# A change to a kernel

A Trainium2 kernel in raw Bass. Each change is traced through the code before it is run; then its result is given, and at the end why.

## The inputs

The reference program's inputs, by name, type and shape:

~~~text
x: float32 [4, 512, 128]
ctx_1024: float32 [4, 77, 128]
itok_BxS_0_255: int32 [4, 512]
mask_BxSxS2_if1: int32 [4, 512, 77]
mask_BxS2_bk0: bool [4, 77]
mask_SxS2_bk1: bool [512, 77]
L0_xattn_Wq: float32 [128, 128]
L0_xattn_bq: float32 [128]
L0_xattn_Wk: float32 [128, 128]
L0_xattn_bk: float32 [128]
L0_xattn_Wv: float32 [128, 128]
L0_xattn_bv: float32 [128]
L0_ffn_ln_g: float32 [128]
L0_ffn_ln_b: float32 [128]
L0_ffn_attn_w: float32 [128, 128]
L0_ffn_attn_b: float32 [128]
L0_ffn_gate_w: float32 [128, 8]
L0_ffn_w1: float32 [8, 128, 512]
L0_ffn_b1: float32 [8, 512]
L0_ffn_w2: float32 [8, 512, 128]
L0_ffn_b2: float32 [8, 128]
L0_ffn_next_w: float32 [128, 128]
L0_ffn_next_b: float32 [128]
L1_xattn_Wqkv: float32 [128, 384]
L1_xattn_bqkv: float32 [384]
L1_xattn_Wo: float32 [128, 128]
L1_xattn_bo: float32 [128]
L1_ffn_gate_w: float32 [8, 128]
L1_ffn_gate_proj_w: float32 [8, 256, 128]
L1_ffn_up_proj_w: float32 [8, 256, 128]
L1_ffn_down_proj_w: float32 [8, 128, 256]
L2_xattn_Wq: float32 [128, 128]
L2_xattn_bq: float32 [128]
L2_xattn_Wk: float32 [128, 128]
L2_xattn_bk: float32 [128]
L2_xattn_Wv: float32 [128, 128]
L2_xattn_bv: float32 [128]
L2_xattn_Wo: float32 [128, 128]
L2_xattn_bo: float32 [128]
L2_ffn_weight_q: int8 [128, 128]
L2_ffn_weight_scale: float32 [128]
L2_ffn_bias: float32 [128]
L3_xattn_Wqkv: float32 [4, 384, 128]
L3_xattn_bqkv: float32 [4, 384]
L3_xattn_Wo: float32 [4, 128, 128]
L3_xattn_bo: float32 [4, 128]
L3_xattn_Wq_c: float32 [4, 128, 128]
L3_xattn_Wkv_c: float32 [4, 256, 128]
L3_xattn_Wo_c: float32 [4, 128, 128]
L3_xattn_Wg: float32 [4, 512, 128]
L3_xattn_Wu: float32 [4, 512, 128]
L3_xattn_Wd: float32 [4, 128, 512]
L3_xattn_n1: float32 [4, 128]
L3_xattn_n2: float32 [4, 128]
L3_xattn_n3: float32 [4, 128]
L3_xattn_nf: float32 [128]
L3_ffn_router_w: float32 [128, 8]
L3_ffn_router_b: float32 [8]
L3_ffn_expert_w: float32 [8, 128, 128]
L3_ffn_expert_b: float32 [8, 128]
~~~

## The kernel

This version passes the check below. Parts that the changes do not touch are left out, as marked.

~~~python
import numpy as np
import concourse.bass as bass
from concourse import mybir
from contextlib import ExitStack
from itertools import zip_longest
P = 128
B, S, D = 4, 512, 128
NI = S // P
NT = B * NI
SC = 77
SK = SC + SC % 2
MASK_W = (SC + 3) // 4
# ... lines 13 to 25 left out
SLOTS = E8 * ES
SPARE = 2 * B * S
# ... lines 28 to 48 left out
class Table:
# ... lines 50 to 61 left out
    def step(self, name, by, events):
        n = self.count[name] = self.count.get(name, 0) + by
        for ev in events:
            self.value.setdefault(ev, {})[name] = n
            if ev[0] == "free" and ev[1] in self.slots:
                ring, at = self.slots[ev[1]]
                if ev[1] in self.full[ring]:
                    self.full[ring].remove(ev[1])
                    self.idle[ring].append(at)
        return n
    def slot(self, ring, tile):
        if tile not in self.slots:
            if not self.idle[ring]:
                self.idle[ring].append(self.slots[self.full[ring].pop(0)][1])
            at = self.idle[ring].pop(0)
            self.earlier[tile] = self.holds.get((ring, at))
            self.holds[ring, at] = tile
            self.slots[tile] = ring, at
            self.full[ring].append(tile)
        return self.slots[tile][1]
    def freed(self, ring, tile):
        self.slot(ring, tile)
        return ("free", self.earlier[tile]) if self.earlier[tile] else None
class Marks:
# ... lines 86 to 88 left out
    def made(self, name, *events):
        name = f"{self.engine}_{name}"
        self.latest = (name, self.table.step(name, 1, events))
        return self.table.sem(name), 1
    def landed(self, name, *events):
        self.table.step(name, 16, events)
        return self.table.sem(name), 16
    def own(self):
        return {self.latest[0]: self.latest[1]} if self.latest else {}
    def need(self, *events):
        out = {}
        for ev in events:
            if ev is None:
                continue
            for name, n in (ev if isinstance(ev, dict) else self.table.value.get(ev, {})).items():
                if self.known.get(name, 0) < n:
                    out[name] = max(n, out.get(name, 0))
        self.known.update(out)
        return [(self.table.sem(name), n) for name, n in out.items()]
class Rehearsal:
    def then_inc(self, *a):
        return self
# ... lines 111 to 136 left out
    dict(dh=8, stream="y", v=3 * l + 1, masked="l3", alibi=False, proj=True, bias_o=False, rms=True, first=True)
    for l in range(NL)
]
LOAD_AFTER = {0: 2, 1: 3, 2: 4, 3: 5, 4: 6, 5: 7}
MASK_AFTER = {"l0": None, "l1": 0, "l3": 3}
def context_steps(n, b):
    return [[("kv_project", n, b)], [("kv_cut", n, b)], [("kv_spread", n, b, 0)], [("kv_spread", n, b, 2)]]
AHEAD = 3
CLEARS = 9
def cross_steps(n):
    u = UNITS[n]
# ... lines 148 to 157 stand in the diff
            project, split, *spread = context_steps(n, b)
            return in_rows(*zip((0, 2, 4, 7), sum([project, split] + spread, [])), (1, ("turn", "u", n, b)),
                           (5, query[0][0]), (9, query[1][0]))
        s = [[("stats", "u", n, b)]] if u["first"] else []
        first = [[("apply", "u", n, b)], [], [], [("turn", "u", n, b)]] if u["first"] else []
        if (n, b) == (0, 0):
            return s + beside(first, [[("alive", "l0")]] + context_steps(n, b)[:2]) + query + context_steps(n, b)[2:]
        return s + beside(context_steps(n, b), first) + query
    def scores(b):
        s = [[("q_turn", n, b, 0)] + ([("bias_u", n, b)] if u["bias_o"] else [])]
# ... lines 168 to 193 left out
    def finish(b):
        s = [[("o_out", "u", n, b, 1)], [("o_turn", "u", n, b, 1)], [("o_norm", "u", n, b, 1)], []]
        if n == 2:
            return s + [[("out_turn", "u", n, b)], [("out_project", "u", n, b)], [("unit_end", n, b), ("stats", "g1", 0, b)],
                        [("apply", "g1", 0, b)], [("turn", "g1", 0, b)], [("gate", b)]]
# ... lines 199 to 201 left out
    def route(b):
        return in_rows((1, ("choose", b, 0)), (2, ("choose", b, 1)), (6, ("choose", b, 2)), (7, ("rank", b)),
                       (8, ("place", b)), *[(9 + i, ("scatter", b, i)) for i in range(NI)])
    def quantised(b):
        quantise = [("quantise", b, k) for k in range(3)]
        if b > 1:
            return [[[]]] * b + [
                in_rows((3, ("stats", "f2", 0, b)), (5, ("apply", "f2", 0, b)), *zip((7, 9, 11), quantise)),
                in_rows((1, ("turn", "f2", 0, b)), (3, ("f2_matmul", b)), (6, ("stats", "in", 0, b)), (10, ("apply", "in", 0, b)))]
        head = [[("stats", "f2", 0, b)], [("apply", "f2", 0, b)] + quantise]
        tail = [[], [], [("turn", "f2", 0, b)], [("f2_matmul", b)], [("stats", "in", 0, b)], [("apply", "in", 0, b)]]
        if b:
            return [head, tail]
        tail += [[("stats", "s", 0, b), ("variance", "s", 0, b)], [("apply", "s", 0, b)], [], [("turn", "s", 0, b)],
                 [("qkv", 0, b, 0)], [("qkv", 0, b, 1), ("bias_o", 0)]]
        return [head, tail, [[("rotate", 0, b, k)] for k in range(6)] + [[("cut_q", 0, b)], [("cut_k", 0, b)]]]
    if n == 3:
        items = [[prepare(b), scores(b), attend(b)] for b in range(B)]
        items[1][1] = beside(items[1][1], [[("clear", k)] for k in range(CLEARS)])
# ... lines 221 to 224 left out
    after = (lambda b: [route(b)]) if n == 2 else (lambda b: [])
# ... lines 226 to 228 left out
def in_rows(*placed):
    rows = [[] for _ in range(SELF_ROWS)]
# ... lines 231 to 233 left out
def self_steps(l):
    def normalise(b):
        return in_rows((6, ("stats", "s", l, b)), (8, ("variance", "s", l, b)), (12, ("apply", "s", l, b)))
    def project_in(b):
        return in_rows((0, ("turn", "s", l, b)), (4, ("qkv", l, b, 0)), (8, ("qkv", l, b, 1)))
    def rotate(b, *rows):
        return in_rows(*[(row, ("rotate", l, b, k)) for k, row in rows])
    def prepare(b, g):
        if (l, b, g) == (0, 0, 0):
            return in_rows((11, ("qk_turn", l, b, g)))
        if (l, b) == (0, 0) and g < 3:
            return beside(in_rows((8, ("qk_turn", l, b, g))),
                          in_rows((0, ("stats", "s", l, 1)), (2, ("variance", "s", l, 1)), (4, ("apply", "s", l, 1)),
                                  (8, ("turn", "s", l, 1)), (10, ("qkv", l, 1, 0)), (12, ("qkv", l, 1, 1)))
                          if g == 1 else rotate(1, *[(k, 3 * k) for k in range(5)]))
        if b == 0 and l:
            return beside(in_rows((8, ("qk_turn", l, b, g))),
                          [in_rows((4, ("turn", "s", l, 1)), (10, ("qkv", l, 1, 0))),
# ... lines 252 to 283 left out
    begin = in_rows((0, ("stats", "s", l, 0)), (0, ("variance", "s", l, 0)), (2, ("apply", "s", l, 0)), (4, ("turn", "s", l, 0)),
                    (6, ("qkv", l, 0, 0)), (8, ("qkv", l, 0, 1)), (9, ("bias_o", l)))
    turned = beside(rotate(0, *[(k, k // 2) for k in range(6)]), in_rows((3, ("cut_q", l, 0)), (3, ("cut_k", l, 0))),
                    in_rows((5, ("stats", "s", l, 1)), (5, ("variance", "s", l, 1)), (9, ("apply", "s", l, 1))))
# ... lines 288 to 358 left out
def build(nc, io):
# ... lines 360 to 363 left out
    with ExitStack() as ctx:
        T = Table(nc, ctx)
# ... lines 366 to 370 left out
        A = sb("A", [P, 8192])
# ... lines 372 to 378 left out
        v_self = bufs("v_self", 3, lambda n: (A[:, 1536 * n + 2048:1536 * n + 3584] if n < 2 else sb("v_third", [P, 1536])[:, :])
# ... lines 380 to 389 left out
        prob = bufs("prob", 6, lambda n: sb(f"prob{n}", [P, 2 * S]))
# ... lines 391 to 426 left out
        slots_in, slots_out = (nc.dram_tensor(name, (SLOTS + SPARE, D), F32) for name in ("slots_in", "slots_out"))
# ... lines 428 to 431 left out
        share = flat[:, 0:2 * NT].rearrange("p (k t) -> p k t", k=2)
        slot = flat[:, 2 * NT:4 * NT].bitcast(I32).rearrange("p (k t) -> p k t", k=2)
# ... lines 434 to 502 left out
        def sync(e):
            m = Marks(T, "sp")
            need, landed = m.need, m.landed
            def unit(n):
# ... lines 507 to 509 left out
                e.dma_start(buf[:, 0:U_BQ], io["unit_w"][n]).then_inc(*landed(f"load_unit{n}"))
                e.dma_start(buf[:, U_BQ:U_W], io["unit_rows"][n].partition_broadcast(P)).then_inc(
                    *landed(f"load_unit{n}", ("unit", n)))
            def attention_weights(l):
# ... lines 514 to 516 left out
                e.dma_start(att_w[:, 0:L_BQKV], io["att_w"][l]).then_inc(*landed(f"load_att{l}"))
                e.dma_start(att_w[:, L_BQKV:L_ATT], io["att_rows"][l].partition_broadcast(P)).then_inc(
                    *landed(f"load_att{l}", ("att_w", l)))
            def ffn_weights(l):
# ... lines 521 to 523 left out
                e.dma_start(ffn_w[:, :], io["ffn_w"][l]).then_inc(*landed(f"load_ffn{l}", ("ffn_w", l)))
            e.dma_start(cst[:, :], io["consts"]).then_inc(*landed("load_const", ("const",)))
# ... lines 526 to 529 left out
            for dst, src in ((ctxT[:, :, :], io["ctxT"]), (ub[:, :, :], io["unit_b"])):
                e.dma_start(dst, src).then_inc(*landed("load_context", ("context",)))
# ... lines 532 to 536 left out
            for dst, src in ((vec[:, :], io["vecs"]), (mats[:, :], io["mats"]), (rows[:, :], io["rows"].partition_broadcast(P)),
                             (expert_b[:, :], io["expert_b"]), (wq8_words[:, :], io["wq8"])):
                e.dma_start(dst, src).then_inc(*landed("load_small", ("small",)))
            unit(1)
            e.dma_start(w1, io["w1"]).then_inc(*landed("load_experts0"))
            e.dma_start(w2, io["w2"]).then_inc(*landed("load_experts0", ("experts0",)))
# ... lines 543 to 548 left out
            def f0_hidden(b, i):
                if (b, i) == (0, 0):
# ... lines 551 to 555 left out
                    e.dma_start(slots_out[SLOTS:SLOTS + SPARE, :].rearrange("(p c) d -> p c d", p=P),
                                blank.unsqueeze(1).broadcast_to([P, SPARE // P, D])).then_inc(*landed("clear_spare", ("slots_blank",)))
            def f0_down(b):
                if b == B - 1:
                    for w in need(("f0_down", b)):
                        e.wait_ge(*w)
                    for dst, name in ((gate1, "gate1"), (up1, "up1"), (down1, "down1")):
                        e.dma_start(dst, io[name]).then_inc(*landed("load_experts1", ("experts1",)))
            def mask_load():
# ... lines 565 to 567 left out
                e.dma_start(am_w, io["attn_mask"].rearrange("(i p) k -> p i k", p=P)).then_inc(*landed("load_masks1"))
                e.dma_start(pm_w, io["pad_mask"].partition_broadcast(P)).then_inc(*landed("load_masks1", ("masks1",)))
# ... lines 570 to 575 left out
            def fetch(n, b, g, hp):
                tile, name = ("masked_q", n, b, g, hp), UNITS[n]["masked"]
                at = T.slot("masked_q", tile)
                to, sem, q = masked_q[at], f"fetch{at}", q_g[T.slot("q_g", ("q_g", n, b, g // 2))][:, g % 2, :]
                for w in need(T.freed("masked_q", tile), ("q_filled", n, b, g), ("mask_k", name)):
                    e.wait_ge(*w)
                if 2 * g + hp < AHEAD:
                    e.dma_start(to[HR:MASKED, :, :].bitcast(F32), mask_rows[name][:, b, :].unsqueeze(1).broadcast_to([SC, 2, S])).then_inc(
                        *landed(sem))
                for ii in range(2):
                    r = HR * (2 * hp + ii)
                    e.dma_start(to[0:HR, ii, :].bitcast(F32), q[r:r + HR, :].bitcast(F32)).then_inc(*landed(sem, *([tile] if ii else [])))
            def fetch_keys(n, b, half):
                tile = ("masked_k", n, b, half)
                at = T.slot("masked_k", tile)
# ... lines 591 to 596 left out
            def extras():
                for w in need(("values", 2, B - 1, G - 1)):
                    e.wait_ge(*w)
                e.dma_start(k_extra, io["k_extra"]).then_inc(*landed("load_extras", ("extras",)))
            def slots_of(x8, dram):
                return dram[ES * x8:ES * x8 + ES, :].rearrange("(p c) d -> p (c d)", p=P)
            def slots_in_(x8):
                for w in need(*[("scattered", b) for b in range(B)], T.freed("prob", ("xs", x8))):
                    e.wait_ge(*w)
                e.dma_start(prob[T.slot("prob", ("xs", x8))][:, 0:ES], slots_of(x8, slots_in)).then_inc(
                    *landed(f"load_slots{x8}", ("xs", x8)))
# ... lines 608 to 612 left out
            def masks3(k):
                if k == 0:
# ... lines 615 to 617 left out
                    e.dma_start(seg_i, io["seg"]).then_inc(*landed("load_segments", ("segments",)))
            def out_project(kind, k, b):
                if kind == "s" and b == B - 1 and k + 1 < NL:
                    attention_weights(k + 1)
                elif kind == "s" and b == B - 1:
# ... lines 623 to 625 left out
                    e.dma_start(att_w[:, 0:E8 * D], io["expert_w"]).then_inc(*landed("load_experts3", ("experts3",)))
# ... lines 627 to 645 left out
        def tensor(e):
# ... lines 647 to 653 left out
            def mask_turn(name):
                for b in range(B):
# ... lines 656 to 661 left out
                    i_mm.then_inc(*made("turn", tile))
            def turn(kind, k, b):
                tile = ("turn", kind, k, b)
# ... lines 665 to 672 left out
                i_mm.then_inc(*made("turn", tile, *ends))
# ... lines 674 to 692 left out
            def turn_queries(out, qt, g):
                h = HG * g
                for i in range(NI):
                    i_mm = mm(out[:, P * i:P * i + P], qt[:, i, h:h + HG, :].rearrange("p h r -> p (h r)"), ident,
                              turn=True)
# ... lines 698 to 747 left out
            def values(n, b, g):
# ... lines 749 to 760 left out
                i_mm.then_inc(*made("values", ("values", n, b, g), ("free", ("prob", n, b, g, 0)),
                                    ("free", ("prob", n, b, g, 1)), *([tile] if g % 2 else [])))
# ... lines 763 to 805 left out
            def f0_down(b):
# ... lines 807 to 815 left out
                i_mm.then_inc(*made("f0", tile, *(("free", held) for _, held in f0_hidden_tiles(b))))
# ... lines 817 to 844 left out
            def f1_turn(x8):
# ... lines 846 to 851 left out
                i_mm.then_inc(*made("turn", tile, ("free", held)))
# ... lines 853 to 937 left out
            def self_values(l, b, g, j):
                tile = ("o", "s", l, b, g // 2)
                a, vs = acc[T.slot("acc", tile)], v_self[T.slot("v_self", ("vs", l, b))]
                first, last = (g % 2, j) == (0, 0), (g % 2, j) == (1, NI - 1)
# ... lines 942 to 945 left out
                (_, pitch), at_key = self_tile(min(j, 2)), 2 * P if j == 3 else 0
                for i in range(HG):
# ... lines 948 to 953 left out
                    p = prob[T.slot("prob", pb)][:, at1:at1 + S - P * j]
                    at0 = head_at(g, i)
                    i_mm = mm(a[HR * i:HR * i + HR, P * j:S], vs[:, j, at0:at0 + HR], p, start=(g % 2, j) == (0, 0),
                              stop=last)
                if last:
                    ends += [tile] + ([("free", ("vs", l, b))] if g == G - 1 else [])
# ... lines 960 to 967 left out
            def f3_down(l, b, i):
# ... lines 969 to 976 left out
                if i == NI - 1:
                    ends = [("free", ("ffn_w", l))] if b == B - 1 else []
                    i_mm.then_inc(*made("f3_down", tile, *[("free", held) for _, held in f3_hidden_tiles(l, b)], *ends))
# ... lines 980 to 987 left out
            def m_turn(b):
# ... lines 989 to 993 left out
                for i in range(NI):
                    i_mm = mm(a[0:E8, P * i:P * i + P], hot1[:, i, :], ident, turn=True)
# ... lines 996 to 1024 left out
            do = dict(mask_turn=mask_turn, turn=turn, kv_project=kv_project, q_project=q_project, q_turn=q_turn,
# ... lines 1026 to 1031 left out
            for kind, *at in ORDER:
                if kind in do:
                    do[kind](*at)
                yield
        def vector(e):
# ... lines 1037 to 1053 left out
            for n in range(8):
                e.tensor_scalar(ubs[:, n, :], ub[:, n, :], const("kscale4" if n in (1, 2) else "kscale8"), None,
                                ALU.mult).then_inc(*made("begin", ("begun", "dve")))
            yield
            def find_alive(name):
                if name == "l0":
                    for w in need(own(), ("begun", "pool"), ("mask",)):
                        e.wait_ge(*w)
                    e.tensor_scalar(bias_q[:, :, 0:SC], mask_raw, 0.0, NEG, ALU.is_equal, ALU.mult).then_inc(
                        *made("mask", ("mask_q", "l0"), ("free", raw0)))
                after = {"l0": None, "l1": ("q_alive", 0, B - 1), "l3": ("q_alive", 2, B - 1)}[name]
                for w in need(own(), after):
                    e.wait_ge(*w)
                e.tensor_reduce(alive[:, :], bias_q[:, :, 0:SC], AX.X, ALU.max).then_inc(*made("mask"))
                for w in need(own()):
# ... lines 1069 to 1075 stand in the diff
                mo = moments[T.slot("moments", ("moments", kind, k, b))]
                st = mo[:, 0:6 * NI].rearrange("p (i c) -> p i c", i=NI)
                for w in need(own(), ready):
                    e.wait_ge(*w)
                for i in range(NI):
                    e.bn_stats(st[:, i, :], src[:, i, :]).then_inc(*made("stats"))
                if kind != "s":
                    variance(kind, k, b)
            def moments_of(kind, k, b, i):
                stream, *_ = norm_of(kind, k, b)
                mo = moments[T.slot("moments", ("moments", kind, k, b))]
                for w in need(own()):
                    e.wait_ge(*w)
                e.bn_stats(mo[:, 6 * i:6 * i + 6], tiles(streams[stream], b)[:, i, :]).then_inc(*made("stats"))
            def variance(kind, k, b):
                _, _, eps, rms, _ = norm_of(kind, k, b)
# ... lines 1092 to 1097 left out
                for i in range(NI):
                    e.bn_aggr(mv[:, i, :], st[:, i, :]).then_inc(*made("stats"))
# ... lines 1100 to 1102 left out
                if rms:
                    e.tensor_tensor(ve, mean, mean, ALU.mult).then_inc(*made("stats"))
                    for w in need(own()):
                        e.wait_ge(*w)
                    e.scalar_tensor_tensor(out=ve, in0=ve, scalar=eps, in1=var, op0=ALU.add, op1=ALU.add).then_inc(
                        *made("stats", ("variance", kind, k, b)))
                else:
                    e.tensor_scalar(ve, var, eps, None, ALU.add).then_inc(*made("stats", ("variance", kind, k, b)))
            def apply(kind, k, b):
# ... lines 1112 to 1127 left out
                for i in range(NI):
                    if rms:
                        i_op = e.tensor_scalar(dst[:, i, :], src[:, i, :], r[:, i:i + 1], None, ALU.mult)
                    else:
                        i_op = e.tensor_scalar(dst[:, i, :], src[:, i, :], mv[:, i, 0:1], r[:, i:i + 1], ALU.subtract,
                                               ALU.mult)
                    i_op.then_inc(*made("apply", *((("applied", kind, k, b), *ends,
                                                    ("free", ("rstd", kind, k, b)),
                                                    ("free", ("moments", kind, k, b))) if i == NI - 1 else ())))
            def kv_project(n, b):
# ... lines 1138 to 1142 left out
                e.scalar_tensor_tensor(out=whole, in0=s[:, 0:G * SK].rearrange("p (g k) -> p g k", g=G),
                                       scalar=const("kscale4" if u["dh"] == 4 else "kscale8"),
                                       in1=ubs[:, n, :].unsqueeze(2).broadcast_to([P, G, SK]), op0=ALU.mult,
                                       op1=ALU.add).then_inc(*made("kv"))
# ... lines 1147 to 1151 left out
                e.tensor_tensor(heads_of(vx[0:SC, b, :])[:, :, :, 0:dh], pv, bv, ALU.add).then_inc(
                    *made("kv", ("free", ("kv_project", n, b))))
            def kv_cut(n, b):
# ... lines 1155 to 1157 left out
                if UNITS[n]["alibi"]:
                    e.tensor_tensor(whole, whole, k_extra, ALU.add).then_inc(*made("kv"))
# ... lines 1160 to 1164 left out
                e.tensor_scalar(whole, whole, const("pick")[:, 0:1], None, ALU.mult).then_inc(*made("kv"))
            def kv_spread(n, b, i0):
# ... lines 1167 to 1169 left out
                for i in (i0, i0 + 1):
                    r = slice(HR * i, HR * i + HR)
                    e.scalar_tensor_tensor(out=kx[r, i, :, SK * b:SK * b + SK], in0=high[r],
                                           scalar=const("pick")[r, 1:2], in1=whole[r], op0=ALU.mult,
                                           op1=ALU.add).then_inc(*made("kv", *([("kv", n, b)] if i == HG - 1 else [])))
            def q_project(n, b):
# ... lines 1176 to 1179 left out
                e.tensor_tensor(qkv[:, :, 0:D], by_tile(s[:, 0:S]),
                                wt[:, U_BQ:U_BQ + D].unsqueeze(1).broadcast_to([P, NI, D]), ALU.add).then_inc(
# ... lines 1182 to 1213 left out
            def o_norm(kind, k, b, g):
# ... lines 1215 to 1225 left out
                e.tensor_tensor(out, v[:, :, :, 0:dh], rc.unsqueeze(3).broadcast_to([P, NI, 2 * HG, dh]),
                                ALU.mult).then_inc(*made("o", ("o_norm", kind, k, b, g), ("free", tile)))
            def out_project(kind, k, b):
# ... lines 1229 to 1236 left out
                e.tensor_tensor(dst, by_tile(s[:, 0:S]), dst, ALU.add).then_inc(
                    *made("out", ("free", ("out_project", kind, k, b)),
                          ("added", kind, k, b) if biased else (stream, v + 1, b)))
            def f0_attn(b):
# ... lines 1241 to 1247 left out
                e.scalar_tensor_tensor(out=hT[:, b, :], in0=s[:, 0:S], scalar=vec[:, V_ATTB:V_ATTB + 1],
                                       in1=t[:, 0:S], op0=ALU.add, op1=ALU.add).then_inc(
                    *made("f0", ("f0_hT", b), ("free", ("f0_attn", b)), ("free", ("f0_in", b))))
            def f0_down(b):
# ... lines 1252 to 1254 left out
                for i in range(NI):
                    x8 = (NI * b + i) % E8
                    e.tensor_scalar(y2[:, P * i:P * i + P], s[:, P * i:P * i + P], vec[:, V_B2 + x8:V_B2 + x8 + 1],
                                    None, ALU.add).then_inc(
                        *made("f0", *([("f0_biased", b), ("free", ("f0_down", b))] if i == NI - 1 else [])))
            def f0_next(b):
                s, y2 = wide[T.slot("wide", ("f0_next", b))], prob[T.slot("prob", ("f0_out", b))]
# ... lines 1262 to 1264 left out
                e.tensor_tensor(by_tile(y2[:, 0:S]), by_tile(s[:, 0:S]), nb, ALU.add).then_inc(
                    *made("f0", ("f0_ahead", b), ("free", ("f0_next", b))))
            def masks1():
                _, _, am, pm = raw_masks1()
# ... lines 1269 to 1275 left out
                e.tensor_scalar(bias_q[:, :, 0:SC], bias_q[:, :, 0:SC], 0.0, NEG, ALU.is_gt, ALU.mult).then_inc(
# ... lines 1277 to 1285 left out
            def shares(n, out, mx, name):
                e.tensor_reduce(mx, out, AX.X, ALU.add).then_inc(*made(name))
# ... lines 1288 to 1292 left out
                e.tensor_tensor(out, out, mx.unsqueeze(2).broadcast_to([P, n, E8]), ALU.mult).then_inc(*made(name))
            def first_max(pv, n, mx, c, hot1, name, *ends):
# ... lines 1295 to 1302 left out
                e.tensor_tensor(c, c, const("rev").unsqueeze(1).broadcast_to([P, n, E8]), ALU.mult).then_inc(*made(name))
# ... lines 1304 to 1312 left out
            def choose(b, k):
# ... lines 1314 to 1323 left out
                elif k == 1:
                    first_max(probs, NI, tops[:, 0, :], cand, hot[:, 0], name)
                    e.tensor_tensor(cand, hot[:, 0], probs, ALU.mult).then_inc(*made(name))
# ... lines 1327 to 1332 left out
                else:
                    first_max(probs, NI, tops[:, 1, :], cand, hot[:, 1], name)
                    e.tensor_copy(hot_b, hot).then_inc(*made(name, ("chosen", b)))
                    e.tensor_tensor(most[:, 0, :], tops[:, 0, :], tops[:, 1, :], ALU.add).then_inc(*made(name))
                    e.tensor_tensor(ranks, hot, const("place").rearrange("p (k e) -> p k e", k=2).unsqueeze(2)
                                    .broadcast_to([P, 2, NI, E8]), ALU.mult).then_inc(*made(name))
                    for w in need(own()):
                        e.wait_ge(*w)
                    e.tensor_scalar(most[:, 0, :], most[:, 0, :], 1e-9, None, ALU.add).then_inc(*made(name))
                    e.tensor_reduce(home, ranks, AX.X, ALU.add).then_inc(*made(name))
# ... lines 1343 to 1348 left out
                    e.tensor_tensor(tops, tops, most[:, 0, :].unsqueeze(1).broadcast_to([P, 2, NI]), ALU.mult).then_inc(
                        *made(name))
            def place(b):
                name, at = "place", slice(NI * b, NI * b + NI)
# ... lines 1353 to 1355 left out
                e.tensor_tensor(ranks, hot, v, ALU.mult).then_inc(*made(name, ("free", ("rank", b))))
                for w in need(own()):
                    e.wait_ge(*w)
                e.tensor_reduce(mine, ranks, AX.X, ALU.add).then_inc(*made(name))
                for w in need(own()):
                    e.wait_ge(*w)
                e.tensor_tensor(goal, mine, home, ALU.add).then_inc(*made(name))
                for w in need(own()):
                    e.wait_ge(*w)
                e.scalar_tensor_tensor(out=goal, in0=mine, scalar=float(CAP) + 0.5, in1=goal, op0=ALU.is_lt,
                                       op1=ALU.mult).then_inc(*made(name))
                for w in need(own()):
                    e.wait_ge(*w)
                e.tensor_tensor(slot[:, :, at], goal, const("spare").rearrange("p (k t) -> p k t", k=2)[:, :, at],
                                ALU.add).then_inc(*made(name, ("placed", b)))
                e.scalar_tensor_tensor(out=share[:, :, at], in0=mine, scalar=float(CAP) + 0.5, in1=tops, op0=ALU.is_lt,
                                       op1=ALU.mult).then_inc(*made(name))
                e.tensor_reduce(seen, hot[:, :, :, :].rearrange("p k t e -> p k e t"), AX.X, ALU.add).then_inc(*made(name))
# ... lines 1374 to 1377 left out
                else:
                    e.tensor_tensor(base_b, base_b, seen, ALU.add).then_inc(*made(name))
            def f1_hidden(x8, c, h):
                s, half = wide[T.slot("wide", ("f1_hidden", x8, c, h))], expert_hidden(x8)[:, c, EH * h:EH * h + EH]
                for w in need(("f1_silu", x8, c, h)):
                    e.wait_ge(*w)
                e.tensor_tensor(half, s[:, S:S + EH], half, ALU.mult).then_inc(
                    *made("f1_mul", ("f1_mul", x8, c, h), ("free", ("f1_hidden", x8, c, h))))
            def f1_down(x8):
                s, held = wide[T.slot("wide", ("f1_down", x8))], ("ys", x8)
                for w in need(("f1_down", x8), T.freed("ys", held)):
# ... lines 1389 to 1409 stand in the diff
                if k == 0:
                    for w in need(own(), T.freed("f2_scale", ("f2", b))):
                        e.wait_ge(*w)
                    e.tensor_reduce(sc, h[:, :, :], AX.X, ALU.max, apply_absolute_value=True).then_inc(*made("f2"))
                    for w in need(own()):
                        e.wait_ge(*w)
                    e.tensor_scalar(sc, sc, 1e-6, 1.0 / 127.0, ALU.max, ALU.mult).then_inc(*made("f2"))
                    for w in need(own()):
                        e.wait_ge(*w)
                    e.reciprocal(inv, sc).then_inc(*made("f2"))
                elif k == 1:
                    for w in need(own()):
                        e.wait_ge(*w)
                    for i in range(NI):
                        e.tensor_scalar(h[:, i, :], h[:, i, :], inv[:, i:i + 1], MAGIC, ALU.mult, ALU.add).then_inc(
                            *made("f2"))
                else:
                    for w in need(own()):
                        e.wait_ge(*w)
                    e.tensor_scalar(h[:, :, :], h[:, :, :], -MAGIC, -128.0, ALU.add, ALU.max).then_inc(*made("f2"))
# ... lines 1430 to 1432 left out
            def f2_matmul(b):
# ... lines 1434 to 1437 left out
                for i in range(NI):
                    e.scalar_tensor_tensor(out=hv[:, i, :], in0=s[:, P * i:P * i + P], scalar=xs[:, i:i + 1],
                                           in1=rows[:, R_WS:R_WS + P], op0=ALU.mult, op1=ALU.mult).then_inc(
# ... lines 1441 to 1443 left out
                e.tensor_tensor(hv, hv, rows[:, R_QB:R_QB + P].unsqueeze(1).broadcast_to([P, NI, D]),
                                ALU.add).then_inc(*made("f2", ("f2_out", b)))
            def masks3(k):
# ... lines 1447 to 1449 left out
                if k == 0:
# ... lines 1451 to 1455 left out
                    e.tensor_scalar(seg_lo, seg, -float(LOOKBACK), None, ALU.add).then_inc(*made("mask"))
# ... lines 1457 to 1467 left out
                else:
                    for w in need(own()):
                        e.wait_ge(*w)
                    e.tensor_scalar(bq, late, NEG, None, ALU.mult).then_inc(
                        *made("mask", ("mask_q", "l3"), ("free", ("raw", "l3"))))
                    find_alive("l3")
            def qkv_project(l, b, half):
# ... lines 1475 to 1479 left out
                e.tensor_tensor(qkv[:, 2 * half:2 * half + 2, 0:2 * D], v[:, :, 0:2 * D], bias[:, :, 0:2 * D],
                                ALU.add).then_inc(*made("qkv", ("qkv_added", l, b, half)))
            def bias_o(l):
# ... lines 1483 to 1485 left out
                e.tensor_tensor(row, wide[T.slot("wide", ("bias_o", l))][:, 0:P], row, ALU.add).then_inc(
# ... lines 1487 to 1512 left out
            def f3_hidden(l, b, c):
# ... lines 1514 to 1516 left out
                e.tensor_tensor(h, s[:, S:2 * S], h, ALU.mult).then_inc(
                    *made("f3_mul", ("f3_mul", l, b, c), ("free", ("f3_hidden", l, b, c))))
            def f3_add(l, b):
# ... lines 1520 to 1522 left out
                e.tensor_tensor(dst, by_tile(acc[T.slot("acc", ("f3_down", l, b))][:, :]), dst, ALU.add).then_inc(
                    *made("f3_add", ("y", 3 * l + 3, b), ("free", ("f3_down", l, b))))
            def m_route(b):
                lg = moe_views(b)[0]
                for w in need(own(), ("m_route", b), T.freed("prob", ("route", b))):
                    e.wait_ge(*w)
                e.tensor_tensor(lg, acc[T.slot("acc", ("m_route", b))][:, 0:NI * E8].rearrange("p (i e) -> p i e", e=E8),
                                rows[:, R_RB:R_RB + E8].unsqueeze(1).broadcast_to([P, NI, E8]), ALU.add).then_inc(
                    *made("route", ("free", ("m_route", b))))
            def m_softmax(b):
                lg, pv, _, _, mx, _, _ = moe_views(b)
# ... lines 1534 to 1537 left out
            def m_first(b):
                _, pv, c, hot1, mx, _, _ = moe_views(b)
                first_max(pv, NI, mx, c, hot1, "route", ("m_hot", b))
            def m_spread(b, pair):
# ... lines 1542 to 1545 left out
                e.tensor_tensor(own_tokens(b, pair), s[:, :].rearrange("p (k s) -> p k s", k=2),
                                hT[:, b, :].unsqueeze(1).broadcast_to([P, 2, S]), ALU.mult).then_inc(
                    *made("moe", ("m_own", b, pair), ("free", tile)))
            def m_sum(b):
# ... lines 1550 to 1552 left out
                for i in range(NI):
                    xt = x[:, NI * b + i, :]
                    e.scalar_tensor_tensor(out=xt, in0=a[:, P * i:P * i + P], scalar=mx[:, i:i + 1], in1=xt, op0=ALU.mult,
                                           op1=ALU.add).then_inc(
# ... lines 1557 to 1568 left out
        def scalar(e):
# ... lines 1570 to 1585 left out
            def turn(kind, k, b):
                tile, ends = ("turn", kind, k, b), []
# ... lines 1588 to 1591 left out
                    for w in need(tile, T.freed("prob", held) if k == 0 else None, ("small",)):
# ... lines 1593 to 1609 left out
            def apply(kind, k, b):
# ... lines 1611 to 1645 left out
                for w in need(tile, T.freed("prob", pb)):
# ... lines 1647 to 1712 left out
                for w in need(tile, T.freed("prob", pb)):
# ... lines 1714 to 1727 left out
            def m_turn(b):
                *_, hot_t, hot_b = moe_views(b)
# ... lines 1730 to 1734 left out
            do = dict(mask_turn=mask_turn, turn=turn, apply=apply, qkv=qkv_project, q_turn=q_turn, q_full=q_full, logits=logits,
# ... lines 1736 to 1738 left out
            for kind, *at in ORDER:
                if kind in do:
                    do[kind](*at)
                yield
        def gpsimd(e):
            m = Marks(T, "pool")
            need, made, own, landed = m.need, m.made, m.own, m.landed
# ... lines 1746 to 1762 left out
            def stats(kind, k, b):
# ... lines 1764 to 1776 left out
            def q_project(n, b):
# ... lines 1778 to 1783 left out
                e.tensor_tensor(v, v, alive[:, NI * b:NI * b + NI].unsqueeze(2).broadcast_to([P, NI, 16 * dh]),
                                ALU.mult).then_inc(*made("q", ("q_alive", n, b)))
# ... lines 1786 to 1799 left out
            def bias_u(n, b):
# ... lines 1801 to 1805 left out
                e.tensor_tensor(dst, dst, bias.unsqueeze(1).broadcast_to([P, NI, D]), ALU.add).then_inc(
                    *made("out", ("biased", n, b), *([("free", ("unit_w", n))] if b == B - 1 else [])))
            def out_project(kind, k, b):
# ... lines 1809 to 1814 left out
                e.tensor_tensor(dst, dst, bias.unsqueeze(1).broadcast_to([P, NI, D]), ALU.add).then_inc(
                    *made("out", ("y", 3 * k + 1, b), *ends))
            def add_o(n, b):
# ... lines 1818 to 1820 left out
                e.tensor_tensor(dst, dst, o_tok[T.slot("o_tok", held)][:, :, :], ALU.add).then_inc(
                    *made("out", ("x", UNITS[n]["v"] + 1, b), ("free", held)))
            def f0_next(b):
                dst, y2 = tiles(x, b), prob[T.slot("prob", ("f0_out", b))]
                for w in need(own(), ("f0_after", b)):
                    e.wait_ge(*w)
                e.tensor_tensor(dst, dst, by_tile(y2[:, S:2 * S]), ALU.add).then_inc(
                    *made("out", ("x", 2, b), ("free", ("f0_out", b))))
            def scatter(b, i):
                held = ("hn", "g1", 0, b)
                for w in need(("placed", b), ("slots_blank",)):
                    e.wait_ge(*w)
                for k in range(2):
                    t = NI * b + i
                    e.indirect_dma_start(slots_in[:, :], bass.IndirectOffsetOnAxis(slot[:, k, t:t + 1], 0),
                                         hn[T.slot("hn", held)][:, i, :], None).then_inc(
                        *landed(f"scatter{b}", ("scattered", b), ("free", held)))
            def gather(b, i):
                held = ("got", b)
                for w in need(*[("stored_slots", x8) for x8 in range(E8)], T.freed("prob", held)):
                    e.wait_ge(*w)
                for k in range(2):
# ... lines 1843 to 1858 stand in the diff
                for buf in v_self:
                    for t in range(NI):
                        e.memset(heads_of(buf[:, t, :])[:, :, :, VSUM], 1.0).then_inc(*made("clear", ("cleared",)))
            def f2_matmul(b):
                dst, held = tiles(x, b), ("f2_hid", b)
                for w in need(own(), ("f2_out", b)):
                    e.wait_ge(*w)
                e.tensor_tensor(dst, dst, f2_hid[T.slot("f2_hid", held)][:, :, :], ALU.add).then_inc(
                    *made("out", ("x", 7, b), ("free", held)))
            def masks3(k):
                if k == 0:
# ... lines 1870 to 1872 left out
            def rotate(l, b, k):
# ... lines 1874 to 1876 left out
                if k < 2:
# ... lines 1878 to 1881 left out
                    e.tensor_tensor(rot[:, :, :, to], qk[:, :, :, other],
                                    sn[:, :, to].unsqueeze(2).broadcast_to([P, NI, 32, 4]), ALU.mult).then_inc(*made("rope"))
                elif k < 4:
# ... lines 1885 to 1887 left out
                    e.tensor_tensor(qk[:, t], qk[:, t], cs[:, t].unsqueeze(2).broadcast_to([P, 2, 32, 8]),
                                    ALU.mult).then_inc(*made("rope"))
                else:
# ... lines 1891 to 1893 left out
                    e.tensor_tensor(rot[:, t], rot[:, t], qk[:, t], ALU.add).then_inc(
# ... lines 1895 to 1911 left out
            def self_logits(l, b, g, j, h0):
                pb = ("sprob", l, b, g, j, h0)
                every, many = (self_tile(j)[1], 2) if j < 2 else (2 * P, 4)
                v = prob[T.slot("prob", pb)][:, 0:every * many].rearrange("p (i k) -> p i k", i=many)[:, :, 0:P]
                for w in need(pb):
                    e.wait_ge(*w)
                e.affine_select(out=v, in_=v, compare_op=ALU.is_ge, fill=0.0, base=0, pattern=[[0, many], [1, P]],
                                channel_multiplier=-1).then_inc(*made("causal", ("scaused", l, b, g, j, h0)))
            def m_add(b):
                h, dst = hn[T.slot("hn", ("hn", "m0", 0, b))], tiles(x, b)
                for w in need(own(), ("applied", "m0", 0, b)):
                    e.wait_ge(*w)
                e.tensor_tensor(h[:, :, :], h[:, :, :], rows[:, R_NF:R_NF + P].unsqueeze(1).broadcast_to([P, NI, D]),
                                ALU.mult).then_inc(*made("out"))
                for w in need(own(), ("x", 7, b)):
                    e.wait_ge(*w)
# ... lines 1928 to 1934 stand in the diff
                if kind in do:
                    do[kind](*at)
                yield
        programs = (tensor, vector, scalar, gpsimd, sync)
        for _ in zip_longest(*(program(Rehearsal()) for program in programs)):
            pass
        T.again()
        block = ctx.enter_context(nc.Block())
        @block.sync
        def _(e):
            for _ in sync(e):
                pass
        @block.tensor
        def _(e):
            for _ in tensor(e):
                pass
        @block.vector
        def _(e):
            for _ in vector(e):
                pass
        @block.scalar
        def _(e):
            for _ in scalar(e):
                pass
        @block.gpsimd
        def _(e):
            for _ in gpsimd(e):
# ... lines 1962 to 2009 left out
def layout(i):
# ... lines 2011 to 2042 left out
    for l in range(NL):
        att_w[l, :, L_QKV:L_QKV + 384] = i["L3_xattn_Wqkv"][l].T
        for at in (L_QKV, L_QKV + P):
            att_w[l, :, at:at + P] = by_slot(att_w[l, :, at:at + P], 8)
# ... lines 2047 to 2051 left out
        for at in (0, P):
            att_rows[l, at:at + P] = by_slot(att_rows[None, l, at:at + P], 8)
        att_rows[l, 384:] = i["L3_xattn_bo"][l]
    vecs = z((P, VEC_W), f)
    for at, name in ((V_N1, "L3_xattn_n1"), (V_N2, "L3_xattn_n2"), (V_N3, "L3_xattn_n3")):
        vecs[:, at:at + NL] = i[name].T
    for at, name in ((V_LNG, "L0_ffn_ln_g"), (V_LNB, "L0_ffn_ln_b"), (V_ATTB, "L0_ffn_attn_b")):
        vecs[:, at] = i[name]
# ... lines 2060 to 2091 left out
~~~

## The check

Each version is built for the chip and then run in the instruction-level simulator with its race detector on. The run must end, and the outputs must be finite and agree with the reference within bounds. A version can fail by a data race, a semaphore race, a deadlock, NaN or inf, wrong values, a read of memory that it has not written, or a refusal by the build. The simulator fills memory that was never written with NaN and refuses most reads of bytes that still belong to an earlier tile.

## Change 1, to the kernel above

~~~diff
--- before.py
+++ after.py
@@ -148,10 +148,9 @@
     def prepare(b):
         query = [[("q_project", n, b)], [("q_cut", n, b)]]
         if n == 3:
-            s = [[], [], []] if b == 1 else []
-            s += [[("f1_add", b, 0)], [("stats", "u", n, b)], [("apply", "u", n, b)], [], [("turn", "u", n, b)]] + query
-            if b == 0:
-                s = [[("f1_add", b, i)] for i in range(NI)] + s[1:]
+            s = [[]] if b == 1 else []
+            s += [[("f1_add", b, i)] for i in range(NI)] + [[("stats", "u", n, b)], [("apply", "u", n, b)], [],
+                                                            [("turn", "u", n, b)]] + query
             got = [[("gather", b + 1, i)] for i in range(NI)] if b + 1 < B else []
             return beside(s, [[]] * (6 if b == 1 else 3) + ([[]] * (NI - 1) + got[:2] + [[]] * 2 + got[2:] if b == 0 else got))
         if n >= 4 and b == 0:
@@ -1069,7 +1068,7 @@
                     e.wait_ge(*w)
                 e.tensor_scalar(alive[:, :], alive[:, :], 0.0, None, ALU.is_equal).then_inc(*made("mask", ("alive", name)))
             def stats(kind, k, b):
-                if (kind, k, b) == ("u", 3, 0):
+                if (kind, k) == ("u", 3):
                     return variance(kind, k, b)
                 stream, ready, _, _, _ = norm_of(kind, k, b)
                 src = hn[T.slot("hn", ("hn", "f0", 0, b))] if stream == "h1" else tiles(streams[stream], b)
@@ -1389,21 +1388,18 @@
                     e.wait_ge(*w)
                 e.tensor_copy(ys[T.slot("ys", held)], s[:, 0:ES]).then_inc(
                     *made("f1_add", held, ("free", ("f1_down", x8))))
-            def f1_add(b, tile):
-                got = prob[T.slot("prob", ("got", b))]
-                several = [tile] if b == 0 else range(NI)
-                for w in need(own(), *[("got", b, i) for i in several], ("x", 4, b)):
+            def f1_add(b, i):
+                got, t = prob[T.slot("prob", ("got", b))], NI * b + i
+                for w in need(own(), ("got", b, i), ("x", 4, b)):
                     e.wait_ge(*w)
                 for k in range(2):
+                    at, last = P * (NI * k + i), (k, i) == (1, NI - 1)
                     for w in need(own()):
                         e.wait_ge(*w)
-                    for i in several:
-                        t, at = NI * b + i, P * (NI * k + i)
-                        e.scalar_tensor_tensor(out=x[:, t, :], in0=got[:, at:at + P], scalar=share[:, k, t:t + 1],
-                                               in1=x[:, t, :], op0=ALU.mult, op1=ALU.add).then_inc(
-                            *made("f1_add", *([("x", 5, b), ("free", ("got", b))] if (k, i) == (1, NI - 1) else [])))
-                if b == 0:
-                    moments_of("u", 3, b, tile)
+                    e.scalar_tensor_tensor(out=x[:, t, :], in0=got[:, at:at + P], scalar=share[:, k, t:t + 1],
+                                           in1=x[:, t, :], op0=ALU.mult, op1=ALU.add).then_inc(
+                        *made("f1_add", *([("x", 5, b), ("free", ("got", b))] if last else [])))
+                moments_of("u", 3, b, i)
             def quantise(b, k):
                 h, xs = hn[T.slot("hn", ("hn", "f2", 0, b))], f2_scale[T.slot("f2_scale", ("f2", b))]
                 sc, inv = xs[:, 0:NI], xs[:, NI:2 * NI]
@@ -1843,16 +1839,18 @@
                     t, at = NI * b + i, P * (NI * k + i)
                     e.indirect_dma_start(prob[T.slot("prob", held)][:, at:at + P], None, slots_out[:, :],
                                          bass.IndirectOffsetOnAxis(slot[:, k, t:t + 1], 0)).then_inc(
-                        *landed(f"gather{i}", held, ("got", b, i)))
+                        *landed(f"gather{b}_{i}", held, ("got", b, i)))
+            def slots_in_(x8):
+                if x8 == 0:
+                    for w in need(("slots_blank",)):
+                        e.wait_ge(*w)
+                    e.memset(v_self[2], 0.0).then_inc(*made("clear"))
             def clear(k):
                 for w in need(("f1_down", E8 - 1)):
                     e.wait_ge(*w)
                 if k < CLEARS - 1:
                     e.memset(A[:, 640 * k:640 * k + 640], 0.0).then_inc(*made("clear"))
                     return
-                for w in need(("slots_blank",)):
-                    e.wait_ge(*w)
-                e.memset(v_self[2], 0.0).then_inc(*made("clear"))
                 for w in need(own()):
                     e.wait_ge(*w)
                 e.memset(k_tok[:, :, :, MROW:MROW + 2], 1.0).then_inc(*made("clear"))
@@ -1928,7 +1926,7 @@
                 e.tensor_tensor(dst, dst, h[:, :, :], ALU.add).then_inc(*made("out", ("x", 8, b)))
             do = dict(alive=alive_, q_project=q_project, stats=stats, variance=variance, rotate=rotate,
                       q_cut=q_cut, out_project=out_project, add_o=add_o, f0_next=f0_next, clear=clear,
-                      scatter=scatter, gather=gather, bias_u=bias_u,
+                      slots_in=slots_in_, scatter=scatter, gather=gather, bias_u=bias_u,
                       f2_matmul=f2_matmul, masks3=masks3, cut_q=cut_q, cut_k=cut_k, self_logits=self_logits,
                       m_add=m_add)
             for kind, *at in ORDER:
~~~

### Trace

1. The hunks, in order.
 - `prepare`, n == 3: four `f1_add(b, i)` steps for every b, one leading empty row for b = 1 instead of three.
 - `stats` on VectorE: the early return to `variance` now covers every `("u", 3, b)`.
 - `f1_add`: one token tile per call, ending in `moments_of("u", 3, b, i)`. Touches x, `got` tiles in the `prob` ring, `share` and the `moments` ring.
 - `gather`: the semaphore name changes from `gather{i}` to `gather{b}_{i}`.
 - GpSimd `slots_in_`: new. It carries the `v_self[2]` memset and the `slots_blank` wait, both moved out of `clear(8)`.
 - `do` on GpSimd gains `slots_in`.

2. Rows of `prepare`.
 - b = 0, before: four adds, then `s[1:]` = stats, apply, empty, turn, two query rows, ten rows in all. After: the same ten.
 - b = 1, before: 3 + 5 + 2 = 10 rows with the add in row 3. After: 1 + 4 + 4 + 2 = 11 rows, with adds in rows 1 to 4, stats in 5, apply in 6, turn in 8 and query in 9 and 10.
 - b = 2 and 3, before: seven rows. After: ten, with adds in rows 0 to 3.
 - `got` for b = 0 sits in rows 6, 7, 10, 11; for b = 1 in rows 6 to 9; for b = 2 in rows 3 to 6; for b = 3 there is none.

 Stats follows the last add in each case, so no tile is aggregated before its moments are issued.

3. Does `f1_add` keep its dependencies? For b = 2, i = 0: `need(own(), ("got", 2, 0), ("x", 4, 2))`, then the k = 0 op on t = 8 with `got[:, 0:128]`. After `need(own())`, the k = 1 op uses `at` = 128·4 = 512. For i = 3, k = 1: `at` = 128·7 = 896, ending at 1024, the width of `prob` (2·S). `last` is true only at (1, 3), so `("x", 5, 2)` and the `got` release are stamped on the eighth op. That op comes last on VectorE, so the count covers the other seven. The k = 1 op reads x written by k = 0 on the same engine. The Trainium skill on VectorE says its DRAIN does not make such a read safe, and `need(own())` supplies the semaphore wait. This closes the read-after-write.

4. Are the moments complete and in the right place? `moments_of` waits on `own()`, which is the k = 1 op, then writes `mo[:, 6 * i:6 * i + 6]`. The four calls fill columns 0 to 23. `stats` writes the same area through `mo[:, 0:6 * NI]` viewed as (i, c). Each column block is written by exactly one call before `variance` aggregates them. `variance`'s own wait lines are left out; b = 0 already entered it from this path, so the function does not depend on `stats` having run its loop. The stream comes from `norm_of` and x5 is its ready version, which is the value just written.

5. Can the `moments` slot be overwritten while live? `moments_of` has no `T.freed`, but neither do the printed lines of `stats`. The previous holder is released by `apply` on VectorE, and `own()` follows it on that engine. What changes is the lifetime: for b = 3 the slot is taken in row 0 and released in row 5, where it used to run from row 1 to row 2. A neighbouring `("stats", "f2", 0, b)`, with its `apply` in the next row, may overlap. A third holder inside five rows is not visible in the printed schedule. The ring length and column placement are left out, so this stays a small residue.

6. Does `gather{b}_{i}` match its wait? Two indirect DMAs, k = 0 and 1, each add 16, so `("got", b, i)` maps to 32 on its own semaphore. The wait on 32 needs both in full. Under the old name, batch b's target was 32(b + 1) on a shared count; now no other batch can fill it. The DMA page of the Trainium skill warns that two in-flight DMAs sharing one semaphore can satisfy a partial wait; here only the two that the consumer needs together share one, and the wait is for their total. The count goes from 4 names to 16. A NeuronCore has 256 semaphores, of which some are reserved, and the printed names suggest a total well below that, though it cannot be formed exactly. No race here.

7. Does the longer life of `got` upset the six `prob` slots? For b = 2 it is held until row 3 instead of row 0, and `gather(3, 0)` starts in row 3. `beside(s, ...)` names the adds first, and the last add of row 3 releases `got(2)`. For b = 1, release is in row 4 and the next gather in row 6. In the old schedule one `got` was already live beside the attention tiles from row 3 or 6 to the end of the column, so one `got` in the early rows is the same pressure. If `slot` does choose a held tile, writers obtain `T.freed`, so the result is a wait, not an overwrite. A cycle would need VectorE, ahead of the last add, to wait on work behind that blocked writer; no printed line forces it.

8. Who else uses `v_self[2]` when the memset moves earlier? `bufs("v_self", 3, ...)` gives n = 2 its own buffer `v_third`, outside A, so the `("f1_down", E8 - 1)` wait that protects A's regions is not needed for it by its address. The other wait, `("slots_blank",)`, moves with the memset, which fits a blank DMA source kept there. The definition of `blank` is left out, as is any further alias of `v_third`. If an expert-stage tensor lived there, the memset would now race; no printed line places one.

9. Is the memset ordered with the later column of ones? `clear(8)` still does `need(own())` before `memset(k_tok...)` and the `VSUM` memsets. `clear(7)` precedes it with a `made("clear")`, and the `v_self[2]` memset is earlier in the same Pool stream and normally in the same semaphore count. A later Pool op may replace `latest`, but its completion follows that of the earlier memset in the same Pool stream, so a wait for it covers that memset too. `("cleared",)` is stamped on the last of the ones, so readers of `v_self[2]` still wait past both. Closed.

10. Name and dispatch checks. GpSimd's `slots_in_` has an underscore, so `slots_in[:, :]` in `scatter` still means the DRAM tensor. Only x8 == 0 issues anything. The wait on `slots_blank` cannot hang: `scatter` on the same queue already waits for it before any slot is loaded. A memset into SBUF is legal on GpSimd. The ORDER entry itself is left out; sync's function of the same form implies it.

11. Weighing. The adds, the moments and the semaphore totals check out by number. The riskiest new access is the earlier `e.memset(v_self[2], 0.0)`; the carried-over `need(("slots_blank",))` and the separate `sb("v_third", ...)` close it as far as is printed. The residue is unseen aliases and the `moments` ring length. The forecast is a pass.

Verdict before the run: it passes the check (chance of passing: 79 in 100).

### Result

The version passed the check. It also gave the right result on a Trainium2 chip.

## Why change 1 passed

A near version failed with a semaphore race:

~~~text
SemaphoreRace: Pool (I-24666) increments semaphore 186:gather0 from 96 to 112 and is not ordered after DVE (I-16309)'s wait for it >= 96, which can be met by Pool (I-24626) (incremented it to 80), Pool (I-24629) (incremented it to 96) and also by Pool (I-24629) (incremented it to 96) and this update: on hardware the wait may pass after either.
~~~

From that version to this one:

~~~diff
--- before.py
+++ after.py
@@ -1840,5 +1840,5 @@
                     e.indirect_dma_start(prob[T.slot("prob", held)][:, at:at + P], None, slots_out[:, :],
                                          bass.IndirectOffsetOnAxis(slot[:, k, t:t + 1], 0)).then_inc(
-                        *landed(f"gather{i}", held, ("got", b, i)))
+                        *landed(f"gather{b}_{i}", held, ("got", b, i)))
             def slots_in_(x8):
                 if x8 == 0:
~~~

The easiest place to break was the split of `f1_add(b, i)` against a gather semaphore shared by all batches. Under `gather{i}`, the two gathers of batch b bring the total to 32(b + 1), so `f1_add(2, 0)` waits for `gather0` >= 96. `gather(3, 0)` then takes the same semaphore from 96 to 112.

The near version's message names this: DVE I-16309 waits for 96, Pool I-24626 and I-24629 give 80 and 96, and Pool I-24666 goes to 112 without being ordered after that wait. In the new rows for b = 2 the adds are in rows 0 to 3 and `got` in rows 3 to 6, the closest spacing of the three batches that issue gathers.

`landed(f"gather{b}_{i}", held, ("got", b, i))` removes the shared count. Each name receives two increments of 16, for k = 0 and 1, and its wait is for 32, so no later gather touches it. The rule comes from the message; the Trainium skill's DMA page states the same hazard for two in-flight DMAs sharing one semaphore.

The earlier passing kernel had the shared name too. There all of batch 2's adds were in row 0; likely some wait ordered the next gathers after that call's wait or after the increments it counted, but the deciding lines are not printed.

The trace in hindsight. Step 6 decided it: the old target 32(b + 1) gives the message's 96 at b = 2, and the new name gives 32 from two increments.

Step 9 is loose in "stamped on the last of the ones": `made("clear", ("cleared",))` stands on every one, NI = 4 for each of 3 buffers, 12 in all; a later stamp overwrites the count, so its conclusion survives.

Step 6's "well below" 256 was a guess: the near version already numbers `gather0` 186, and the change adds 12 names. The pass settles that they fit.

Steps 5, 7, 8 and 10 rested on left-out lines: the `moments` ring, `beside`, aliases of `v_third`, and ORDER. The checked run showed no fault from them, and the chip run gave the right result.

To carry over. When a wait on a DMA semaphore is split into smaller waits or moved nearer to the next batch's DMA, check that each later increment of that semaphore is ordered after the wait or after the increments that the wait counts; a name per batch and tile closes this within the semaphore limit.
